# Hand-ordered drain for the fused bucket/tile software pipeline: `stages` stops at the last bucket, and each engine gets an explicit `ending` list

A Trainium2 kernel in raw Bass, reviewed for correctness before it was run.

## The reference

~~~python
import numpy as np
import jax
import jax.numpy as jnp
def _softmax(x, axis=-1):
    return jax.nn.softmax(x, axis=axis)
def _gelu(x):
    return jax.nn.gelu(x, approximate=True)
def _silu(x):
    return jax.nn.silu(x)
def _sigmoid(x):
    return jax.nn.sigmoid(x)
def _layernorm(x, axis=-1, eps=1e-05):
    m = jnp.mean(x, axis=axis, keepdims=True)
    v = jnp.var(x, axis=axis, keepdims=True)
    return (x - m) / jnp.sqrt(v + eps)
def _scatter_add(tgt, idx, src, axis=0):
    return tgt.at[idx].add(src)
def _segment_sum(src, seg, n):
    return jax.ops.segment_sum(src, seg, n)
kernel_name = 'mk_gnn_ffn_d1_gnn_r32_fc9f8d'
def setup_inputs(seed: int=0):
    np.random.seed(seed)
    _w = jnp.asarray
    def _rec_inputs():
        import jax
        import jax.numpy as jnp
        _gk = jax.random.key(seed)
        x = -0.000202 + 1 * jax.random.normal(jax.random.fold_in(_gk, 1), (3125, 256), jnp.float32)
        _s = jax.random.randint(jax.random.fold_in(_gk, 2), (25000,), 0, 3125, jnp.int32)
        _d = jax.random.randint(jax.random.fold_in(_gk, 3), (25000,), 0, 3125, jnp.int32)
        _loop = jnp.arange(3125, dtype=jnp.int32)
        src = jnp.concatenate([_s, _d, _loop])
        dst = jnp.concatenate([_d, _s, _loop])
        _o = jnp.argsort(dst, stable=True)
        src = src[_o]
        dst = dst[_o]
        edge_attr3_3x1 = 0.000555802 + 0.999374 * jax.random.normal(jax.random.fold_in(_gk, 12), (53125, 3, 1), jnp.float32)
        edge_attr3_5x1 = 0.0012042 + 1.00028 * jax.random.normal(jax.random.fold_in(_gk, 13), (53125, 5, 1), jnp.float32)
        edge_attr_64 = -8.62073e-06 + 0.999901 * jax.random.normal(jax.random.fold_in(_gk, 14), (53125, 64), jnp.float32)
        edge_weight1 = jax.random.uniform(jax.random.fold_in(_gk, 15), (53125, 1), jnp.float32, 0.0, 0.999998)
        return (x, src, dst, edge_attr3_3x1, edge_attr3_5x1, edge_attr_64, edge_weight1)
    x, src, dst, edge_attr3_3x1, edge_attr3_5x1, edge_attr_64, edge_weight1 = _rec_inputs()
    def _L0_gnn_setup():
        import jax, jax.numpy as jnp
        import numpy as np
        LN_EPS = 1e-05
        def _layernorm(x, g, b):
            m = jnp.mean(x, axis=-1, keepdims=True)
            v = jnp.var(x, axis=-1, keepdims=True)
            return (x - m) / jnp.sqrt(v + LN_EPS) * g + b
        key = jax.random.key(seed)
        ks = jax.random.split(key, 16)
        N, E, D, P = (25000, 15625, 256, 64)
        def rn(k, shape, scale=1.0):
            return jax.random.normal(k, shape, dtype=jnp.float32) * scale
        return {'x': rn(ks[0], (N, D)), 'rbf_r': rn(ks[1], (E, P)), 'factor_r': jax.random.uniform(ks[2], (E, 1), dtype=jnp.float32), 'sph_v0': rn(ks[3], (E, 5, 1)), 'sph_v1': rn(ks[4], (E, 3, 1)), 'W_down': rn(ks[5], (D, P), D ** (-0.5)), 'b_down': jnp.zeros((P,), jnp.float32), 'W_up0': rn(ks[6], (P, 2 * P), P ** (-0.5)), 'b_up0': jnp.zeros((2 * P,), jnp.float32), 'W_up1': rn(ks[7], (P, 2 * P), P ** (-0.5)), 'W_uph': rn(ks[8], (P, 2 * P), P ** (-0.5)), 'W_n1': rn(ks[9], (6 * P, D), (6 * P) ** (-0.5)), 'b_n1': jnp.zeros((D,), jnp.float32), 'ln_g': jnp.ones((D,), jnp.float32), 'ln_b': jnp.zeros((D,), jnp.float32), 'W_n2': rn(ks[10], (D, D), D ** (-0.5)), 'b_n2': jnp.zeros((D,), jnp.float32), 'j': jax.random.randint(ks[11], (E,), 0, N, dtype=jnp.int32), 'i': jax.random.randint(ks[12], (E,), 0, N, dtype=jnp.int32)}
    _L0_gnn_all = _L0_gnn_setup()
    _L0_gnn_in = {k: v for k, v in _L0_gnn_all.items() if k in ('W_down', 'b_down', 'W_up0', 'b_up0', 'W_up1', 'W_uph', 'W_n1', 'b_n1', 'ln_g', 'ln_b', 'W_n2', 'b_n2')}
    del _L0_gnn_all
    def _L0_ffn_setup():
        import jax, jax.numpy as jnp
        import numpy as np
        C = 256
        HID = 1024
        E = 8
        TEMP = 1.0
        key = jax.random.key(seed)
        ks = jax.random.split(key, 7)
        x = jax.random.normal(ks[0], (8, 512, C), dtype=jnp.float32)
        W1 = jax.random.normal(ks[1], (C, HID), dtype=jnp.float32) * 0.02
        b1 = jnp.zeros((HID,), dtype=jnp.float32)
        Wg = jax.random.normal(ks[2], (HID, E), dtype=jnp.float32) * 0.02
        bg = jnp.zeros((E,), dtype=jnp.float32)
        Wd = jax.random.normal(ks[3], (E, HID, C), dtype=jnp.float32) * 0.02
        bd = jnp.zeros((E, C), dtype=jnp.float32)
        return {'x': x, 'W1': W1, 'b1': b1, 'Wg': Wg, 'bg': bg, 'Wd': Wd, 'bd': bd}
    _L0_ffn_all = _L0_ffn_setup()
    _L0_ffn_in = {k: v for k, v in _L0_ffn_all.items() if k in ('W1', 'b1', 'Wg', 'bg', 'Wd', 'bd')}
    del _L0_ffn_all
    return {'x': x, 'src': src, 'dst': dst, 'edge_attr3_3x1': edge_attr3_3x1, 'edge_attr3_5x1': edge_attr3_5x1, 'edge_attr_64': edge_attr_64, 'edge_weight1': edge_weight1, 'L0_gnn_W_down': _L0_gnn_in['W_down'], 'L0_gnn_b_down': _L0_gnn_in['b_down'], 'L0_gnn_W_up0': _L0_gnn_in['W_up0'], 'L0_gnn_b_up0': _L0_gnn_in['b_up0'], 'L0_gnn_W_up1': _L0_gnn_in['W_up1'], 'L0_gnn_W_uph': _L0_gnn_in['W_uph'], 'L0_gnn_W_n1': _L0_gnn_in['W_n1'], 'L0_gnn_b_n1': _L0_gnn_in['b_n1'], 'L0_gnn_ln_g': _L0_gnn_in['ln_g'], 'L0_gnn_ln_b': _L0_gnn_in['ln_b'], 'L0_gnn_W_n2': _L0_gnn_in['W_n2'], 'L0_gnn_b_n2': _L0_gnn_in['b_n2'], 'L0_ffn_W1': _L0_ffn_in['W1'], 'L0_ffn_b1': _L0_ffn_in['b1'], 'L0_ffn_Wg': _L0_ffn_in['Wg'], 'L0_ffn_bg': _L0_ffn_in['bg'], 'L0_ffn_Wd': _L0_ffn_in['Wd'], 'L0_ffn_bd': _L0_ffn_in['bd']}
def reference(x, src, dst, edge_attr3_3x1, edge_attr3_5x1, edge_attr_64, edge_weight1, L0_gnn_W_down, L0_gnn_b_down, L0_gnn_W_up0, L0_gnn_b_up0, L0_gnn_W_up1, L0_gnn_W_uph, L0_gnn_W_n1, L0_gnn_b_n1, L0_gnn_ln_g, L0_gnn_ln_b, L0_gnn_W_n2, L0_gnn_b_n2, L0_ffn_W1, L0_ffn_b1, L0_ffn_Wg, L0_ffn_bg, L0_ffn_Wd, L0_ffn_bd):
    import jax
    import jax.numpy as jnp
    def _L0_gnn_ref(x, rbf_r, factor_r, sph_v0, sph_v1, W_down, b_down, W_up0, b_up0, W_up1, W_uph, W_n1, b_n1, ln_g, ln_b, W_n2, b_n2, j, i):
        import jax, jax.numpy as jnp
        import numpy as np
        LN_EPS = 1e-05
        def _layernorm(x, g, b):
            m = jnp.mean(x, axis=-1, keepdims=True)
            v = jnp.var(x, axis=-1, keepdims=True)
            return (x - m) / jnp.sqrt(v + LN_EPS) * g + b
        N = x.shape[0]
        _x = x @ W_down + b_down
        l0_pair = _x[j] * rbf_r * factor_r
        agg0 = jax.ops.segment_sum(l0_pair, i, num_segments=N)
        agg1 = jax.ops.segment_sum(l0_pair[:, None, :] * sph_v1, i, num_segments=N)
        aggh = jax.ops.segment_sum(l0_pair[:, None, :] * sph_v0, i, num_segments=N)
        l0_node = _x * agg0 @ W_up0 + b_up0
        l1_node = jnp.sum(jnp.square(_x[:, None, :] * agg1 @ W_up1), axis=1)
        lh_node = jnp.sum(jnp.square(_x[:, None, :] * aggh @ W_uph), axis=1)
        node = jnp.concatenate([l0_node, l1_node, lh_node], axis=-1)
        h = jax.nn.silu(_layernorm(node @ W_n1 + b_n1, ln_g, ln_b))
        return h @ W_n2 + b_n2 + x
    def _L0_ffn_ref(x, W1, b1, Wg, bg, Wd, bd):
        import jax, jax.numpy as jnp
        import numpy as np
        C = 256
        HID = 1024
        E = 8
        TEMP = 1.0
        orig_shape = x.shape
        xf = x.reshape(-1, orig_shape[-1])
        H = jax.nn.gelu(xf @ W1 + b1, approximate=False)
        probs = jax.nn.softmax((H @ Wg + bg) / TEMP, axis=-1)
        assign = jnp.argmax(probs, axis=-1)
        out = jnp.zeros_like(xf)
        for e in range(Wd.shape[0]):
            y = H @ Wd[e] + bd[e]
            sel = (assign == e)[:, None]
            out = out + jnp.where(sel, probs[:, e:e + 1] * y, 0.0)
        return out.reshape(orig_shape)
    x = x + _L0_gnn_ref(_layernorm(x, axis=-1), edge_attr_64, edge_weight1, edge_attr3_5x1, edge_attr3_3x1, L0_gnn_W_down, L0_gnn_b_down, L0_gnn_W_up0, L0_gnn_b_up0, L0_gnn_W_up1, L0_gnn_W_uph, L0_gnn_W_n1, L0_gnn_b_n1, L0_gnn_ln_g, L0_gnn_ln_b, L0_gnn_W_n2, L0_gnn_b_n2, dst, src)
    x = x + _L0_ffn_ref(_layernorm(x, axis=-1)[None], L0_ffn_W1, L0_ffn_b1, L0_ffn_Wg, L0_ffn_bg, L0_ffn_Wd, L0_ffn_bd)[0]
    return x
_drawn_inputs = setup_inputs
def setup_inputs(seed=0):
    import zlib
    import numpy as np
    out = dict(_drawn_inputs(seed))
    spreads = {'L0_gnn_b_down': (0.0, 0.1),
     'L0_gnn_b_up0': (0.0, 0.8),
     'L0_gnn_b_n1': (0.0, 0.8),
     'L0_gnn_ln_g': (1.0, 0.2),
     'L0_gnn_ln_b': (0.0, 0.284),
     'L0_gnn_b_n2': (0.0, 0.1),
     'L0_ffn_b1': (0.0, 0.8),
     'L0_ffn_bg': (0.0, 0.771),
     'L0_ffn_bd': (0.0, 0.8)}
    factors = {'L0_gnn_W_up0': 3.255, 'L0_ffn_W1': 5.499, 'L0_ffn_Wg': 6.137, 'L0_ffn_Wd': 6.776}
    for name, (base, spread) in spreads.items():
        noise = np.random.default_rng([zlib.crc32(name.encode()), seed]).standard_normal(out[name].shape)
        drawn = base * np.exp(spread * noise) if base else spread * noise
        out[name] = jnp.asarray(drawn.astype(out[name].dtype))
    for name, factor in factors.items():
        out[name] = (out[name] * factor).astype(out[name].dtype)
    return out
~~~

## The kernel before

This version passed the check below.

Parts that the change does not touch are left out, as marked.

~~~python
import concourse.bass as bass
from concourse import mybir
from contextlib import ExitStack
F32 = mybir.dt.float32
BF16 = mybir.dt.bfloat16
I32 = mybir.dt.int32
ALU = mybir.AluOpType
ACT = mybir.ActivationFunctionType
AX = mybir.AxisListType
N, D, P, E = 3125, 256, 64, 53125
HID, NE = 1024, 8
S3, S5 = 3, 5
PLANES = 1 + S3 + S5
LN_EPS = 1e-5
L = 128
NT = -(-N // L)
N_FULL = N // L * L
N_TAIL = N - N_FULL
W = 32
NB = -(-N // W)
NK = NB + 1
PAIRS = NB // 2
SLOTS = 5
CAP = SLOTS * L
COLS = E // L
E_TAIL = E - COLS * L
TILES = COLS + 1
CHUNK = 16
CHUNKS = TILES // CHUNK
GRP = 4
REC = P + PLANES + 2
R_FAC, R_DST, R_LOC = P, P + PLANES, P + PLANES + 1
ROWS = NB * CAP
MREC = 2 * D + 2
MSLOTS = (N - NE) // L + NE
MSURE = (MSLOTS - 4) // 4 * 4
TAG = 4096
HALF = HID // L // 2
RING, XRING = 8, 8
AHEAD = 6
RSQRT = float(0x5f3759df)
ZCOLS = 375
WORK = 10632
BW = PLANES * W
def gnn_moe(nc, x, src, dst, sph_b, sph_a, rbf, fac, w_down, b_down, w_up0, b_up0, w_up1, w_uph,
            w_n1, b_n1, ln_g, ln_b, w_n2, b_n2, w1, b1, wg, bg, wd, bd, out):
    ctx = ExitStack()
    with ctx:
        def sb(name, shape, dt=F32):
            return ctx.enter_context(nc.sbuf_tensor(name, shape, dt))
        def sem(name):
            return ctx.enter_context(nc.semaphore(name))
        table = nc.dram_tensor("pair_table", [NT * L, P], F32, kind="Internal").ap()
        srt = nc.dram_tensor("sorted_edges", [ROWS, REC], F32, kind="Internal").ap()
        msrt = nc.dram_tensor("sorted_tokens", [(MSLOTS + 1) * L, MREC], F32, kind="Internal").ap()
# ... lines 56 to 63 left out
        ring = []
        for n in range(RING):
            ring.append(arena[:, at:at + SLOTS * REC].rearrange("p (s r) -> p s r", r=REC))
            at += SLOTS * REC
# ... lines 68 to 186 left out
        posi = [sb(f"posi{n}", [L, CHUNK], I32) for n in range(2)]
        gidx = [sb(f"gidx{n}", [L, SLOTS], I32) for n in range(RING)]
        m1 = sb("m1", [L, NT])
        tok = sb("tok", [L, NT])
# ... lines 191 to 193 left out
        ps = [ctx.enter_context(nc.psum_tensor(f"bank{n}", [L, 512], F32)) for n in range(8)]
        names = """turns ld_idx ld_tail ld_x ld_edge ld_w ld_late zfill zfill_m zeros_set msets x_v place_v consts tbl_out v
            xn_ready xn_read xt_sb pr_ps pr_sb
            oh_ready rank_done rank_read base_ready flds_v flds_a pos_ready sum_in sum_ps spill_set
            g_ready oh_w pair_ready ohs_ready agg_ps agg_sb
            nx_ready up_ps up_sb red_sb n1_ps n1_read ln_v hid_v sil_in sil_out th_ps th_sb y_ps y_read
            xf_ready tx_ps tx_sb h_ps h_sb g_ps g_read
            ex_in ex_out ohx_ready rk_ps moe_rdy tok_out
            mt_ps mt_sb mh_ps mh_sb my_ps my_v my_sb
            sp_ld sp_ix sp_gx sp_v sp_in sp_ps sp_add sp_a sp_b""".split()
        s = {n: sem(n) for n in names}
        ld_rec = [sem(f"ld_rec{n}") for n in range(2)]
        scat = [sem(f"scat{n}") for n in range(2)]
        ld_ring = [sem(f"ld_ring{n}") for n in range(RING)]
        gath = [sem(f"gath{n}") for n in range(XRING)]
        ld_mr = [sem(f"ld_mr{n}") for n in range(4)]
        wr_y = [sem(f"wr_y{n}") for n in range(2)]
        def wait_apart(eng, sm, value):
            eng.wait_ge(sm, value)
            eng.sem_inc(s["turns"], 1)
        def main_cols(a):
            return a[0:COLS * L].rearrange("(p c) -> p c", p=L)
        def tiles(eng, n, body):
            with eng.Fori(0, n // 2) as i:
                body(2 * i, 0)
                body(2 * i + 1, 1)
            if n % 2:
                body(n - 1, 0)
        def buckets(eng, body):
            whole = (NB - AHEAD) // RING
            with eng.Fori(0, whole) as i:
                for j in range(RING):
                    body(i, j)
            for b in range(whole * RING, NB):
                body(b // RING, b % RING)
        def stages(eng, bucket, stage):
            def step(i, half):
                loop = not isinstance(i, int)
                for q in range(4):
                    if loop or 4 * (2 * i + half) + q < NB:
                        bucket(i, 4 * half + q)
                    for lag, run, *more in stage[q]:
                        if loop or 0 <= 2 * i + half - lag < NT + len(more):
                            run(2 * i + half - lag, (half - lag) % 2)
            for n_ in range(4):
                step(n_ // 2, n_ % 2)
            with eng.Fori(2, (NB - AHEAD) // RING) as i:
                step(i, 0)
                step(i, 1)
            for n_ in range((NB - AHEAD) // RING * 2, NT + 4):
                step(n_ // 2, n_ % 2)
        def choose(eng, fused, apart):
            eng.wait_ge(s["spill_set"], 1)
            full = eng.value_load(spill[0:1, 0:1], min_val=0, max_val=1)
            with eng.If(full):
                apart()
            with eng.Else():
                fused()
        def last_tiles(eng):
            used = [eng.value_load(kused[0:1, k:k + 1], min_val=0, max_val=1) for k in range(MSURE, MSLOTS)]
            def where(k, body):
                if k < MSURE:
                    body()
                elif k < MSLOTS:
                    with eng.If(used[k - MSURE]):
                        body()
            return where
        block = ctx.enter_context(nc.Block())
        @block.sync
        def _(sp):
            sp.dma_start(srci[:, 0:COLS], main_cols(src)).then_inc(s["ld_idx"], 16)
            sp.dma_start(dsti[:, 0:COLS], main_cols(dst)).then_inc(s["ld_idx"], 16)
            sp.dma_start(res[:, 0:NT - 1, :], x[0:N_FULL, :].rearrange("(t p) d -> p t d", p=L)).then_inc(s["ld_x"], 16)
            sp.wait_ge(s["msets"], 1)
            sp.dma_start(srci[0:E_TAIL, COLS:TILES], src[COLS * L:E].unsqueeze(1)).then_inc(s["ld_tail"], 16)
            sp.dma_start(dsti[0:E_TAIL, COLS:TILES], dst[COLS * L:E].unsqueeze(1)).then_inc(s["ld_tail"], 16)
            sp.dma_start(res[0:N_TAIL, NT - 1, :], x[N_FULL:N, :]).then_inc(s["ld_x"], 16)
            sp.dma_start(facs[:, 0:COLS], fac[0:COLS * L, :].rearrange("(p c) a -> p (c a)", p=L)).then_inc(s["ld_edge"], 16)
            sp.dma_start(sph3[:, 0:COLS, :], sph_a[0:COLS * L].rearrange("(p c) s a -> p c (s a)", p=L)).then_inc(s["ld_edge"], 16)
            sp.dma_start(sph5[:, 0:COLS, :], sph_b[0:COLS * L].rearrange("(p c) s a -> p c (s a)", p=L)).then_inc(s["ld_edge"], 16)
            sp.dma_start(facs[0:E_TAIL, COLS:TILES], fac[COLS * L:E, :]).then_inc(s["ld_edge"], 16)
            sp.dma_start(sph3[0:E_TAIL, COLS, :], sph_a[COLS * L:E].rearrange("p s a -> p (s a)")).then_inc(s["ld_edge"], 16)
            sp.dma_start(sph5[0:E_TAIL, COLS, :], sph_b[COLS * L:E].rearrange("p s a -> p (s a)")).then_inc(s["ld_edge"], 16)
            def load_chunk(i, par, c0, first=False, last=False):
                if not first:
                    sp.wait_ge(scat[par], CHUNK * 16 * i)
                rows = rbf[0:COLS * L, :].rearrange("(p c) f -> p c f", p=L)
# ... lines 281 to 283 left out
                else:
                    sp.dma_start(rec[par][:, CHUNK - 1:CHUNK, 0:P], rows[:, bass.ds(c0 + CHUNK - 1, 1), :]).then_inc(ld_rec[par], 16)
            load_chunk(0, 0, 0, first=True)
            load_chunk(0, 1, CHUNK, first=True)
            with sp.Fori(1, CHUNKS // 2 - 1) as i:
                load_chunk(i, 0, i * (2 * CHUNK))
                load_chunk(i, 1, i * (2 * CHUNK) + CHUNK)
            end = CHUNKS // 2 - 1
            load_chunk(end, 0, end * 2 * CHUNK)
            load_chunk(end, 1, end * 2 * CHUNK + CHUNK, last=True)
            for par in range(2):
                sp.wait_ge(scat[par], CHUNK * 16 * (CHUNKS // 2))
            by_bucket = srt.rearrange("(b p s) r -> b p s r", b=NB, s=SLOTS)
            def load_bucket(i, j):
                sp.wait_ge(s["pair_ready"], i * RING + j + 1)
                sp.dma_start(ring[j], by_bucket[bass.ds(i * RING + j, 1), :, :, :].rearrange("b p s r -> (b p) s r")).then_inc(ld_ring[j], 16)
            def spill_rows(c, tail=False):
                if not (isinstance(c, int) and c == 0):
# ... lines 302 to 307 left out
            def apart():
                buckets(sp, load_bucket)
                sp.wait_ge(s["pair_ready"], NB + RING)
                spill_rows(0)
                with sp.Fori(1, COLS) as c:
                    spill_rows(c)
                spill_rows(COLS, tail=True)
            choose(sp, lambda: buckets(sp, load_bucket), apart)
            sp.wait_ge(s["pair_ready"], NB + RING)
            sp.wait_ge(s["nx_ready"], NT)
            sp.dma_start(bd_sb, bd.rearrange("(a e) d -> a (e d)", a=1).broadcast_to([L, NE * D])).then_inc(s["ld_late"], 16)
# ... lines 319 to 329 left out
            for k in range(MSURE, MSLOTS):
                where(k, lambda: load_tile(k // 4, k % 4))
        @block.gpsimd
        def _(gp):
            gp.iota(keysf[:, :], pattern=[[1, NK]], base=0, channel_multiplier=0, allow_small_or_imprecise_dtypes=True).then_inc(s["consts"], 1)
            gp.iota(iota_w[:, :], pattern=[[1, W]], base=0, channel_multiplier=0, allow_small_or_imprecise_dtypes=True).then_inc(s["consts"], 1)
            gp.iota(e9[:, :], pattern=[[1, NE + 1]], base=0, channel_multiplier=0, allow_small_or_imprecise_dtypes=True).then_inc(s["consts"], 1)
            gp.iota(kio[:, :], pattern=[[1, MSLOTS]], base=0, channel_multiplier=0, allow_small_or_imprecise_dtypes=True).then_inc(s["consts"], 1)
            gp.iota(tok[:, :], pattern=[[L, NT]], base=0, channel_multiplier=1, allow_small_or_imprecise_dtypes=True).then_inc(s["consts"], 1)
            gp.memset(onesf[:, :], 1.0).then_inc(s["consts"], 1)
            gp.memset(ident[:, :], 0.0).then_inc(s["consts"], 1)
# ... lines 341 to 359 left out
            def gather(i, j):
                x_ = j % XRING
                wait_apart(gp, s["g_ready"], i * RING + j + 1)
                wait_apart(gp, s["pair_ready"], i * RING + j + 1 + RING - XRING)
                for c in range(SLOTS):
                    gp.indirect_dma_start(out=xg[x_][:, c, :], out_offset=None, in_=table[:, :],
# ... lines 366 to 374 left out
            gp.wait_ge(s["tbl_out"], 16)
            choose(gp, lambda: buckets(gp, gather), apart)
            gp.wait_ge(s["zfill_m"], 16)
            gp.wait_ge(s["moe_rdy"], 1)
# ... lines 379 to 395 left out
            for k in range(MSURE, MSLOTS):
                where(k, lambda: write_last(k))
        @block.scalar
        def _(act):
# ... lines 400 to 415 left out
            for o, a in loads:
                act.dma_start(o, a).then_inc(s["ld_w"], 16)
            act.dma_start(b1c[:, :], b1.rearrange("(j p) -> p j", p=L), allow_slow_non_contiguous=True).then_inc(s["ld_w"], 16)
            act.dma_start(w1_sb[:, :, :], w1.rearrange("(k p) h -> p k h", p=L)).then_inc(s["ld_w"], 16)
            for n_, k in (("xt_sb", 1), ("pr_sb", 1), ("agg_sb", 2), ("up_sb", 2), ("sil_out", 2), ("th_sb", 1), ("tx_sb", 1),
# ... lines 421 to 441 left out
            act.wait_ge(s["ld_edge"], 16 * 6)
            fields(0, 0, first=True)
            fields(0, 1, first=True)
            act.wait_ge(s["ld_w"], 16 * (len(loads) + 2))
            with act.Fori(1, CHUNKS // 2) as i:
                for par in range(2):
# ... lines 448 to 452 left out
            def indices(i, j):
                act.wait_ge(ld_ring[j], 16 * i + 16)
                act.wait_ge(s["pair_ready"], i * RING + j + 1)
                act.activation(gidx[j][:, :], ring[j][:, :, R_DST], ACT.Copy).then_inc(s["g_ready"], 1)
            def take_sums(i, j):
                ahead = j + AHEAD
                if not isinstance(i, int) or i * RING + ahead < NB:
                    indices(i + ahead // RING, ahead % RING)
                rows = slice(j % 2 * P, (j % 2 + 1) * P)
                act.wait_ge(s["agg_ps"], i * RING + j + 1 + 2)
                act.activation(agg[rows, bass.ds(i * (RING // 2) + j // 2, 1), :, :].rearrange("p q s w -> p (q s w)"),
                               ps[0][rows, 0:BW], ACT.Copy).then_inc(s["agg_sb"], 1)
            def squares(h):
                def run(t, par):
                    act.wait_ge(s["up_ps"], 2 * t + h + 1 + 4)
                    act.wait_ge(s["n1_ps"], t + 1)
                    act.activation(node[par][:, 0, :, h, :], ps[1][:, 0:2 * W].rearrange("p (q w) -> p q w", q=2),
                                   ACT.Identity, bias=bup[:, :])
                    act.activation(sq[par][:, h, 0:S3, :], ps[1][:, 2 * W:2 * W * (1 + S3)].rearrange("p (s n) -> p s n", s=S3), ACT.Square)
                    act.activation(sq[par][:, h, S3:S3 + S5, :], ps[2][:, 0:2 * W * S5].rearrange("p (s n) -> p s n", s=S5),
                                   ACT.Square).then_inc(s["up_sb"], 1)
                return run
            def silu(t, par):
                act.wait_ge(s["sil_in"], t + 1)
                act.wait_ge(s["th_ps"], t + 1)
                act.activation(hs[par], u[par], ACT.Silu).then_inc(s["sil_out"], 1)
            def turned_h(t, par):
                act.wait_ge(s["th_ps"], t + 1 + 2)
                act.activation(ht[par], ps[5][:, 0:D].rearrange("p (k n) -> p k n", k=2), ACT.Copy).then_inc(s["th_sb"], 1)
            def turned_x(t, par):
                act.wait_ge(s["tx_ps"], t + 1 + 2)
                act.activation(hx[par], ps[5][:, 0:D].rearrange("p (k n) -> p k n", k=2), ACT.Copy).then_inc(s["tx_sb"], 1)
            def gelus(bank, out_, lo):
                for m in range(HALF):
                    done = act.activation(out_[:, lo + m, :], ps[bank][:, m * L:(m + 1) * L], ACT.Gelu, bias=b1c[:, lo + m:lo + m + 1])
                return done
            def gelu(h):
                def run(t, par):
                    act.wait_ge(s["h_ps"], 2 * t + h + 1)
                    act.wait_ge(s["g_ps"], t + 1)
                    gelus(6 + h, hh[0], h * HALF).then_inc(s["h_sb"], 1)
                return run
            def fused():
                stages(act, take_sums, (((1, squares(0)), (3, turned_x)), ((1, squares(1)), (2, turned_h)),
                                        (), ((3, gelu(0)), (3, gelu(1)), (1, silu))))
            def apart():
                buckets(act, take_sums)
                act.wait_ge(s["sp_add"], TILES * PAIRS)
                def tile(t, par):
                    for run in (squares(0), squares(1), silu, turned_h, turned_x, gelu(0), gelu(1)):
                        run(t, par)
                tiles(act, NT, tile)
            for j in range(AHEAD):
                indices(0, j)
            act.dma_start(msrt.rearrange("(p a) r -> p (a r)", p=L).rearrange("p (n c) -> p n c", c=MREC // 2),
                          zeros[:, 0:MREC // 2].unsqueeze(1).broadcast_to([L, 2 * (MSLOTS + 1), MREC // 2])).then_inc(s["zfill_m"], 16)
            choose(act, fused, apart)
            act.wait_ge(s["ex_in"], 1)
            act.activation(le[:, :, :], le[:, :, :], ACT.Exp).then_inc(s["ex_out"], 1)
            def turned_m(t, par):
                act.wait_ge(s["mt_ps"], t + 1)
                act.activation(ht[par], ps[par][:, 0:D].rearrange("p (k n) -> p k n", k=2), ACT.Copy).then_inc(s["mt_sb"], 1)
            def gelu_m(t, par):
                act.wait_ge(s["mh_ps"], t + 1)
                act.wait_ge(s["my_ps"], t + 1)
                gelus(2 + 2 * par, hh2[par], 0)
                gelus(3 + 2 * par, hh2[par], HALF).then_inc(s["mh_sb"], 1)
            def both_m(t, par):
                gelu_m(t, par)
                turned_m(t + 1, 1 - par)
            turned_m(0, 0)
            tiles(act, MSURE - 2, both_m)
            where = last_tiles(act)
            for k in range(MSURE - 2, MSLOTS):
                where(k, lambda: gelu_m(k, k % 2))
                where(k + 1, lambda: turned_m(k + 1, (k + 1) % 2))
        @block.tensor
        def _(pe):
            for n_, k in (("xn_read", 2), ("agg_ps", 2), ("up_ps", 4), ("n1_ps", 2), ("th_ps", 2), ("tx_ps", 2), ("g_ps", 1), ("my_ps", 2)):
                pe.sem_inc(s[n_], k)
# ... lines 533 to 537 left out
            def proj(t, par):
# ... lines 539 to 545 left out
                for k in range(2):
                    nc.tensor.matmul(ps[2][:, 0:P], xnt[par][:, k, :], wdn[:, k, :], start=(k == 0), stop=False)
                nc.tensor.matmul(ps[2][:, 0:P], onesf[0:1, :], bdn_row[:, :], start=False, stop=True)
                for h in range(2):
                    for k in range(2):
# ... lines 551 to 555 left out
            pe.wait_ge(s["base_ready"], 1)
            nc.tensor.matmul(rank, onesf[0:1, :], base4, start=True, stop=True)
            def ranks(i, par):
                for q in range(CHUNK // GRP):
# ... lines 560 to 563 left out
                    for n_, m in ((0, uppb), (1, onesb), (2, onesb), (3, onesb), (4, lowb)):
                        done = nc.tensor.matmul(rank, m[:, :], onehot[:, bass.ds(g * GRP + n_, GRP), :].rearrange("p t k -> p (t k)"),
                                                start=False, stop=True, skip_group_check=True)
                    done.then_inc(s["rank_done"], 1)
            ranks(0, 0)
# ... lines 569 to 576 left out
            pe.wait_ge(s["sum_in"], 1)
            nc.tensor.matmul(ps[7][:, 0:1], onesf[:, :], mxo[:, :], start=True, stop=True).then_inc(s["sum_ps"], 1)
            def sums(i, j):
                o, b = j % 2, i * RING + j
                pe.wait_ge(s["pair_ready"], b + 1 + RING)
                pe.wait_ge(s["ohs_ready"], b + 1 + 2)
                pe.wait_ge(s["agg_sb"], b + 1)
# ... lines 584 to 586 left out
                done.then_inc(s["agg_ps"], 1)
            def up(h):
                def run(t, par):
                    pe.wait_ge(s["nx_ready"], t + 1)
                    pe.wait_ge(s["up_sb"], 2 * t + h + 2)
                    rows = slice(h * P, (h + 1) * P)
                    for bank, lo, k, a, n_ in ((1, 0, 0, 0, 1), (1, 1, 1, 1, S3), (2, 0, 2, 1 + S3, S5)):
                        done = nc.tensor.matmul(ps[bank][:, 2 * W * lo:2 * W * (lo + n_)], wup[rows, k, :],
                                                nx[par][rows, 2 * W * a:2 * W * (a + n_)], start=True, stop=True)
                    done.then_inc(s["up_ps"], 1)
                return run
            def n1(t, par, gates=3):
                pe.wait_ge(s["red_sb"], 2 * t + 2)
                pe.wait_ge(s["n1_read"], t + 1)
                pe.wait_ge(s["g_read"], t + 4 - gates)
                for k in range(3):
                    done = nc.tensor.matmul(ps[3][:, 0:D], node[par][:, k, :, :, :].rearrange("p q h w -> p (q h w)"),
                                            wn1[:, k, :], start=(k == 0), stop=(k == 2))
                done.then_inc(s["n1_ps"], 1)
            def turn_h(t, par):
                pe.wait_ge(s["sil_out"], t + 1 + 2)
                pe.wait_ge(s["tx_sb"], t + 1)
                turn(hs[par], 5).then_inc(s["th_ps"], 1)
            def n2(t, par):
                pe.wait_ge(s["th_sb"], t + 1 + 1)
                pe.wait_ge(s["y_read"], t + 1)
                for k in range(2):
                    done = nc.tensor.matmul(ps[4][:, 0:D], ht[par][:, k, :], wn2[:, k, :], start=(k == 0), stop=(k == 1))
                done.then_inc(s["y_ps"], 1)
            def hidden(out_, a, lo):
                for m in range(HALF):
                    for k in range(2):
                        done = nc.tensor.matmul(out_[:, m * L:(m + 1) * L], w1_sb[:, k, (lo + m) * L:(lo + m + 1) * L],
                                                a[:, k, :], start=(k == 0), stop=(k == 1))
                return done
            def turn_x(t, par):
                pe.wait_ge(s["xf_ready"], t + 1)
                pe.wait_ge(s["th_sb"], t + 1 + 1)
                turn(xf[par], 5).then_inc(s["tx_ps"], 1)
            def lift(h):
                def run(t, par):
                    pe.wait_ge(s["tx_sb"], t + 1 + 1)
                    pe.wait_ge(s["h_sb"], 2 * t + h + 1)
                    hidden(ps[6 + h], hx[par], h * HALF).then_inc(s["h_ps"], 1)
                return run
            def gate(t, par, ahead=2):
                pe.wait_ge(s["h_sb"], 2 * t + 2 + 2)
                pe.wait_ge(s["n1_read"], (min(t + ahead, NT - 1) if isinstance(t, int) else t + ahead) + 1 + 1)
                pe.wait_ge(s["g_read"], t + 3)
                for m in range(HID // L):
                    done = nc.tensor.matmul(ps[3][:, 0:NE], hh[0][:, m, :], wgs[:, m, :], start=(m == 0), stop=(m == HID // L - 1))
                done.then_inc(s["g_ps"], 1)
            def fused():
                stages(pe, sums, (((1, up(0)), (3, turn_x), (4, gate)), ((1, up(1)), (2, turn_h)),
                                  ((1, n1), (2, n2)), ((3, lift(0)), (3, lift(1)))))
            def spill_sums(c, q):
                n_ = c * PAIRS + q
                pe.wait_ge(s["sp_in"], n_ + 1)
                for h in range(2):
                    done = nc.tensor.matmul(ps[0][h * P:(h + 1) * P, 0:BW], sp_pair, sp_ohs[h].rearrange("p k w -> p (k w)"), start=True, stop=True)
                done.then_inc(s["sp_ps"], 1)
            def apart():
                buckets(pe, sums)
                with pe.Fori(0, TILES) as c:
                    with pe.Fori(0, PAIRS) as q:
                        spill_sums(c, q)
                def tile(t, par):
                    up(0)(t, par)
                    up(1)(t, par)
                    n1(t, par, gates=1)
                    turn_h(t, par)
                    n2(t, par)
                    turn_x(t, par)
                    lift(0)(t, par)
                    lift(1)(t, par)
                    gate(t, par, ahead=0)
                tiles(pe, NT, tile)
            choose(pe, fused, apart)
            pe.wait_ge(s["ld_late"], 16 * (1 + NE))
            pe.wait_ge(s["ohx_ready"], 1)
            cells = (NE + 1) * NT
            flat = ohx[:, :, :].rearrange("p e t -> p (e t)")
            nc.tensor.matmul(ps[6][:, 0:cells], lowf[:, :], flat, start=True, stop=True)
            nc.tensor.matmul(ps[7][:, 0:cells], onesf[:, :], flat, start=True, stop=True).then_inc(s["rk_ps"], 1)
            def turn_m(i, j):
                par, t = j % 2, i * 4 + j
                pe.wait_ge(ld_mr[j % 4], (i + j // 4) * 16 + 16)
                pe.wait_ge(s["mt_sb"], t + 1)
                turn(mr[j % 4], par).then_inc(s["mt_ps"], 1)
            def lift_m(i, j):
# ... lines 677 to 700 left out
            for k in range(MSURE - 4, MSLOTS):
                where(k + 1, lambda: lift_m(0, k + 1))
                where(k + 2, lambda: turn_m(0, k + 2))
                where(k, lambda: expert(0, k))
        @block.vector
        def _(dve):
# ... lines 707 to 712 left out
            dve.memset(zeros[:, :], 0.0).then_inc(s["zeros_set"], 1)
            dve.memset(srci[:, COLS:TILES], NB * W)
            dve.memset(dsti[:, COLS:TILES], 0)
            dve.memset(facs[:, COLS:TILES], 0.0)
# ... lines 717 to 721 left out
            dve.memset(mv2[:, :, :], 0.0)
            for n_, k in (("n1_read", 1), ("y_read", 1), ("g_read", 3), ("my_sb", 4), ("pair_ready", RING), ("ohs_ready", 2)):
                dve.sem_inc(s[n_], k)
            dve.wait_ge(s["consts"], 9)
# ... lines 726 to 810 left out
            done.then_inc(s["oh_ready"], 1)
            places(0, 0, first=True)
            places(0, 1, first=True)
            def norm_x(t, par):
                dve.wait_ge(s["xn_read"], t + 1)
# ... lines 816 to 827 left out
            norm_x(NT - 2, 1)
            places(CHUNKS // 2 - 1, 1, last=True)
            norm_x(NT - 1, 0)
            dve.tensor_reduce(mxo[:, :], ovr[:, :], AX.X, ALU.max).then_inc(s["sum_in"], 1)
# ... lines 832 to 837 left out
            def hot(i, j):
                o, b = j % 2, i * RING + j
                dve.wait_ge(s["ohs_ready"], b + 1)
                dve.wait_ge(ld_ring[j], 16 * i + 16)
# ... lines 842 to 845 left out
                dve.tensor_tensor(ohs[o], oh5[o].unsqueeze(2).broadcast_to([L, SLOTS, PLANES, W]),
                                  ring[j][:, :, R_FAC:R_FAC + PLANES].unsqueeze(3).broadcast_to([L, SLOTS, PLANES, W]),
                                  ALU.mult).then_inc(s["ohs_ready"], 1)
            def pairs(i, j):
                x_ = j % XRING
                dve.wait_ge(gath[x_], SLOTS * 16 * (i * (RING // XRING) + j // XRING + 1))
                dve.tensor_tensor(pair[j % 2], xg[x_], ring[j][:, :, 0:P], ALU.mult).then_inc(s["pair_ready"], 1)
                if not isinstance(i, int) or i * RING + j + 1 < NB:
                    hot(i + (j + 1) // RING, (j + 1) % RING)
            def pairx(t, par):
                last = 4 * t + 4
                dve.wait_ge(s["agg_sb"], (min(last, NB) if isinstance(t, int) else last) + 2)
                dve.wait_ge(s["up_ps"], 2 * t + 2)
                dve.tensor_tensor(nx[par].rearrange("p (s q w) -> p q s w", s=PLANES, q=2), agg[:, bass.ds(2 * t, 2), :, :],
                                  xT[:, bass.ds(2 * t, 2), :].unsqueeze(2).broadcast_to([L, 2, PLANES, W]), ALU.mult).then_inc(s["nx_ready"], 1)
            def norms(h):
                def run(t, par):
                    dve.wait_ge(s["up_sb"], 2 * t + h + 1 + 2)
                    for k, a, n_ in ((1, 0, S3), (2, S3, S5)):
                        done = dve.tensor_reduce(node[par][:, k, :, h, :], sq[par][:, h, a:a + n_, :].rearrange("p s (q w) -> p q w s", q=2), AX.X, ALU.add)
                    done.then_inc(s["red_sb"], 1)
                return run
            def layer_norms(n_, h, f):
                sm, k = s["ln_v"], 17 * n_
# ... lines 870 to 887 left out
                if not (h and f):
                    dve.sem_inc(sm, 1)
                wait_apart(dve, sm, k + 2)
                if h:
                    dve.bn_aggr(mv2[:, 0, :], st[0][:, :]).then_inc(sm, 1)
                if f:
                    dve.bn_aggr(mv2[:, 1, :], st[1][:, :]).then_inc(sm, 1)
                if not (h and f):
                    dve.sem_inc(sm, 1)
                dve.wait_ge(sm, k + 4)
                if h:
                    t, par = h
                    dve.scalar_tensor_tensor(u[par], u[par], mv2[:, 0, 0:1], gam[:, :], ALU.subtract, ALU.mult).then_inc(sm, 1)
                else:
                    dve.sem_inc(sm, 1)
                rsqrt(r2[:, :], v2[:, :], a2[:, :], mv2[:, :, 1], sm, k + 5)
                if h:
                    t, par = h
                    dve.scalar_tensor_tensor(u[par], u[par], r2[:, 0:1], bet[:, :], ALU.mult, ALU.add).then_inc(s["sil_in"], 1)
                if f:
                    t, par = f
                    dve.wait_ge(s["tx_ps"], t + 1)
                    dve.tensor_scalar(xf[par], row, mv2[:, 1, 0:1], r2[:, 1:2], ALU.subtract, ALU.mult).then_inc(s["xf_ready"], 1)
                    dve.tensor_scalar(hid[:, bass.ds(t, 1), :].rearrange("p a d -> p (a d)"), row, mv2[:, 1, 0:1], r2[:, 1:2],
                                      ALU.subtract, ALU.mult).then_inc(s["hid_v"], 1)
                    dve.wait_ge(s["hid_v"], t + 1)
                if h:
                    dve.wait_ge(s["sil_in"], h[0] + 1)
            def norm(t, par):
                layer_norms(t, (t, par) if not isinstance(t, int) or t < NT else None,
                            (t - 1, 1 - par) if not isinstance(t, int) or t > 0 else None)
            def take_g(t, par):
                dve.wait_ge(s["g_ps"], t + 1 + 1)
                dve.tensor_tensor(lg[:, bass.ds(t, 1), :], ps[3][:, 0:NE].unsqueeze(1), bgr[:, :].unsqueeze(1), ALU.add).then_inc(s["g_read"], 1)
            def fused():
                stages(dve, pairs, (((1, pairx),), ((1, norms(0)), (4, take_g)), ((1, norms(1)),), ((1, norm, True),)))
            def spill_tile(c):
                def col(a):
                    return a[:, bass.ds(c, 1)]
                dve.tensor_scalar(sp_idx[:, :], col(dstf), 1.0, None, ALU.mult).then_inc(s["sp_ix"], 1)
                dve.scalar_tensor_tensor(sp_fac[:, 0:1], col(ovr), 1.0 / (1 << 20), col(facs), ALU.mult, ALU.mult).then_inc(s["sp_v"], 1)
                dve.wait_ge(s["sp_v"], 3 * c + 1)
                dve.tensor_scalar(sp_fac[:, 1:1 + S3], sph3[:, bass.ds(c, 1), :].rearrange("p a s -> p (a s)"), sp_fac[:, 0:1], None, ALU.mult)
                dve.tensor_scalar(sp_fac[:, 1 + S3:PLANES], sph5[:, bass.ds(c, 1), :].rearrange("p a s -> p (a s)"), sp_fac[:, 0:1], None, ALU.mult)
                dve.tensor_scalar(sp_oh, iota_w[:, :], col(locf), None, ALU.is_equal).then_inc(s["sp_v"], 1)
                dve.wait_ge(s["sp_v"], 3 * c + 2)
                dve.wait_ge(s["sp_ld"], 16 * c + 16)
                dve.wait_ge(s["sp_gx"], 16 * c + 16)
                dve.tensor_tensor(sp_pair, sp_x, sp_rbf, ALU.mult).then_inc(s["sp_v"], 1)
                wait_apart(dve, s["sp_v"], 3 * c + 3)
                with dve.Fori(0, PAIRS) as q:
                    n_ = c * PAIRS + q
                    for h in range(2):
                        done = dve.tensor_tensor(sp_eq[h][:, :], col(keyf), keysf[:, bass.ds(2 * q + h, 1)], ALU.is_equal)
                    done.then_inc(s["sp_a"], 1)
                    dve.wait_ge(s["sp_a"], n_ + 1)
                    for h in range(2):
                        done = dve.tensor_scalar(sp_key[h], sp_oh, sp_eq[h][:, :], None, ALU.mult)
                    done.then_inc(s["sp_b"], 1)
                    dve.wait_ge(s["sp_b"], n_ + 1)
                    for h in range(2):
                        done = dve.tensor_tensor(sp_ohs[h], sp_key[h].unsqueeze(1).broadcast_to([L, PLANES, W]),
                                                 sp_fac.unsqueeze(2).broadcast_to([L, PLANES, W]), ALU.mult)
                    done.then_inc(s["sp_in"], 1)
                    dve.wait_ge(s["sp_ps"], n_ + 1)
                    row = agg[:, bass.ds(q, 1), :, :].rearrange("p q s w -> p (q s w)")
                    dve.tensor_tensor(row, row, ps[0][:, 0:BW], ALU.add).then_inc(s["sp_add"], 1)
                    dve.wait_ge(s["sp_add"], n_ + 1)
            def apart():
                buckets(dve, pairs)
                dve.wait_ge(s["agg_sb"], NB + 2)
                dve.wait_ge(s["pair_ready"], NB + RING)
                with dve.Fori(0, TILES) as c:
                    spill_tile(c)
                def tile(t, par):
                    for run in (pairx, norms(0), norms(1)):
                        run(t, par)
                    layer_norms(2 * t, (t, par), None)
                    layer_norms(2 * t + 1, None, (t, par))
                    take_g(t, par)
                tiles(dve, NT, tile)
            hot(0, 0)
# ... lines 970 to 1062 left out
            for j in range(4):
                finish(0, j, first=True)
            with dve.Fori(1, MSURE // 4) as i:
                for j in range(4):
                    finish(i, j)
            where = last_tiles(dve)
            for k in range(MSURE, MSLOTS):
                where(k, lambda: finish(k // 4, k % 4))
_INS = ["x", "src", "dst", "edge_attr3_5x1", "edge_attr3_3x1", "edge_attr_64", "edge_weight1",
        "L0_gnn_W_down", "L0_gnn_b_down", "L0_gnn_W_up0", "L0_gnn_b_up0", "L0_gnn_W_up1", "L0_gnn_W_uph",
        "L0_gnn_W_n1", "L0_gnn_b_n1", "L0_gnn_ln_g", "L0_gnn_ln_b", "L0_gnn_W_n2", "L0_gnn_b_n2",
        "L0_ffn_W1", "L0_ffn_b1", "L0_ffn_Wg", "L0_ffn_bg", "L0_ffn_Wd", "L0_ffn_bd"]
def kernel(**inputs):
# ... lines 1076 to 1081 left out
    for name in _INS:
        a = _np.ascontiguousarray(inputs[name])
        arrays[f"in_{name}"] = a
        args.append(nc.dram_tensor(f"in_{name}", a.shape, _mybir.dt.from_np(a.dtype), kind="ExternalInput").ap())
    args.append(nc.dram_tensor("out_x", (N, D), _mybir.dt.float32, kind="ExternalOutput").ap())
# ... lines 1087 to 1090 left out
~~~

## The change

The fused path interleaves edge-bucket aggregation with the per-tile node stages, and used to drain by running four more generic steps past the last tile. This version ends the generic steps after the two buckets of the last partial tile. It then gives ACT, PE and DVE an explicit list of the remaining stage calls, packed more tightly so that the last tiles' matmuls, norms and gelus start as soon as their inputs exist. The bank-3 guards of the reordered `n1` and `gate` are adapted through `gates=4` and `ahead=3`.

~~~diff
--- before.py
+++ after.py
@@ -225,24 +225,26 @@
                 for j in range(RING):
                     body(i, j)
             for b in range(whole * RING, NB):
                 body(b // RING, b % RING)
-        def stages(eng, bucket, stage):
-            def step(i, half):
+        def stages(eng, bucket, stage, ending):
+            def step(i, half, part=4):
                 loop = not isinstance(i, int)
-                for q in range(4):
-                    if loop or 4 * (2 * i + half) + q < NB:
-                        bucket(i, 4 * half + q)
-                    for lag, run, *more in stage[q]:
-                        if loop or 0 <= 2 * i + half - lag < NT + len(more):
+                for q in range(part):
+                    bucket(i, 4 * half + q)
+                    for lag, run in stage[q]:
+                        if loop or 0 <= 2 * i + half - lag < NT:
                             run(2 * i + half - lag, (half - lag) % 2)
             for n_ in range(4):
                 step(n_ // 2, n_ % 2)
             with eng.Fori(2, (NB - AHEAD) // RING) as i:
                 step(i, 0)
                 step(i, 1)
-            for n_ in range((NB - AHEAD) // RING * 2, NT + 4):
+            for n_ in range((NB - AHEAD) // RING * 2, NT - 1):
                 step(n_ // 2, n_ % 2)
+            step((NT - 1) // 2, (NT - 1) % 2, part=NB - 4 * (NT - 1))
+            for run, t in ending:
+                run(t, t % 2)
         def choose(eng, fused, apart):
             eng.wait_ge(s["spill_set"], 1)
             full = eng.value_load(spill[0:1, 0:1], min_val=0, max_val=1)
             with eng.If(full):
@@ -493,9 +495,13 @@
                     gelus(6 + h, hh[0], h * HALF).then_inc(s["h_sb"], 1)
                 return run
             def fused():
                 stages(act, take_sums, (((1, squares(0)), (3, turned_x)), ((1, squares(1)), (2, turned_h)),
-                                        (), ((3, gelu(0)), (3, gelu(1)), (1, silu))))
+                                        (), ((3, gelu(0)), (3, gelu(1)), (1, silu))),
+                       [(squares(0), NT - 1), (squares(1), NT - 1), (gelu(0), NT - 4), (gelu(1), NT - 4), (silu, NT - 2),
+                        (turned_x, NT - 3), (turned_h, NT - 2), (gelu(0), NT - 3), (gelu(1), NT - 3), (silu, NT - 1),
+                        (turned_x, NT - 2), (turned_h, NT - 1), (gelu(0), NT - 2), (gelu(1), NT - 2),
+                        (turned_x, NT - 1), (gelu(0), NT - 1), (gelu(1), NT - 1)])
             def apart():
                 buckets(act, take_sums)
                 act.wait_ge(s["sp_add"], TILES * PAIRS)
                 def tile(t, par):
@@ -637,9 +643,14 @@
                     done = nc.tensor.matmul(ps[3][:, 0:NE], hh[0][:, m, :], wgs[:, m, :], start=(m == 0), stop=(m == HID // L - 1))
                 done.then_inc(s["g_ps"], 1)
             def fused():
                 stages(pe, sums, (((1, up(0)), (3, turn_x), (4, gate)), ((1, up(1)), (2, turn_h)),
-                                  ((1, n1), (2, n2)), ((3, lift(0)), (3, lift(1)))))
+                                  ((1, n1), (2, n2)), ((3, lift(0)), (3, lift(1)))),
+                       [(n1, NT - 2), (n2, NT - 3), (up(0), NT - 1), (up(1), NT - 1), (lift(0), NT - 4), (lift(1), NT - 4),
+                        (lambda t, par: n1(t, par, gates=4), NT - 1), (turn_x, NT - 3), (lambda t, par: gate(t, par, ahead=3), NT - 4),
+                        (turn_h, NT - 2), (n2, NT - 2), (lift(0), NT - 3), (lift(1), NT - 3),
+                        (turn_x, NT - 2), (gate, NT - 3), (turn_h, NT - 1), (n2, NT - 1), (lift(0), NT - 2), (lift(1), NT - 2),
+                        (turn_x, NT - 1), (gate, NT - 2), (lift(0), NT - 1), (lift(1), NT - 1), (gate, NT - 1)])
             def spill_sums(c, q):
                 n_ = c * PAIRS + q
                 pe.wait_ge(s["sp_in"], n_ + 1)
                 for h in range(2):
@@ -919,9 +930,11 @@
             def take_g(t, par):
                 dve.wait_ge(s["g_ps"], t + 1 + 1)
                 dve.tensor_tensor(lg[:, bass.ds(t, 1), :], ps[3][:, 0:NE].unsqueeze(1), bgr[:, :].unsqueeze(1), ALU.add).then_inc(s["g_read"], 1)
             def fused():
-                stages(dve, pairs, (((1, pairx),), ((1, norms(0)), (4, take_g)), ((1, norms(1)),), ((1, norm, True),)))
+                stages(dve, pairs, (((1, pairx),), ((1, norms(0)), (4, take_g)), ((1, norms(1)),), ((1, norm),)),
+                       [(norms(1), NT - 2), (pairx, NT - 1), (norm, NT - 2), (norms(0), NT - 1), (norms(1), NT - 1),
+                        (take_g, NT - 4), (norm, NT - 1), (take_g, NT - 3), (norm, NT), (take_g, NT - 2), (take_g, NT - 1)])
             def spill_tile(c):
                 def col(a):
                     return a[:, bass.ds(c, 1)]
                 dve.tensor_scalar(sp_idx[:, :], col(dstf), 1.0, None, ALU.mult).then_inc(s["sp_ix"], 1)
~~~

## The check

The check is the build for the chip, then a run in the instruction-level simulator with its race detector on. The run must end, and the outputs must be finite and agree with the reference within bounds. The ways it can end:

A. it passes
B. a data race: two accesses to the same memory (SBUF, PSUM or DRAM) that nothing orders, a PSUM bank conflict among them
C. a semaphore race: a wait that different increments can meet, or an increment or clear that is not ordered with a wait and can change what the wait sees
D. deadlock or hang: instructions wait on each other for ever, whether the build finds the cycle, the simulator stops, or the run times out
E. NaN or inf turns up in an output or on the way
F. wrong values: finite, but they differ from the reference by more than the check allows
G. a read of memory that was never written or still holds another tile's data, or an access out of bounds
H. the build refuses the kernel: no space, an operand or instruction that the hardware rules do not allow, or a check of the builder such as low-precision accumulation
I. the chip stops the program with an error

## The review, before the run

**Numbers.** NT = 25, NB = 98, RING = 8, AHEAD = 6. Generic steps now cover n = 0..3, the loop n = 4..21, then 22 and 23. A final `step(12, 0, part=2)` covers buckets 96 and 97. All 98 buckets are visited, and dropping the `< NB` test is safe.

**Coverage of the endings.** After the partial step 24, each engine owes the following:
- ACT owes squares 24, gelu 21–24, silu 23–24, turned_x 22–24 and turned_h 23–24.
- PE owes up 24, n1 23–24, n2 22–24, lift 21–24, turn_x 22–24, turn_h 23–24 and gate 21–24.
- DVE owes norms(1) 23, pairx 24, norms 24, norm 23–25 and take_g 21–24.

Each list holds exactly these calls once. The parity `t % 2` agrees with `(half - lag) % 2`. `norm(25)` still gives `h = None, f = (24, 0)`.

**Buffers, found safe.**
- `nx`: `pairx(24)` waits `up_ps >= 50`, which is 4 + 46, so up(1)(22) has read `nx[0]`. Its `agg_sb` wait is 100, which is all 98 sums plus 2.
- `node` and `sq`: `squares(0)(24)` waits `n1_ps >= 25`, so n1(22) is done.
- Banks 1 and 2: up(0)(24) waits `up_sb >= 50` (squares(1)(23)). up(1)(24) waits for squares(0)(24).
- Bank 5: turn_x(22) waits `th_sb >= 24` (turned_h(22)). turn_h(23) waits `tx_sb >= 24` (turned_x(22)).
- `ht` and `hx`: turn_h(24) follows n2(22) on PE, and turn_x(24) follows lift(22).
- `hh[0]`: gelu(t) waits `g_ps >= t + 1`, which means gate(t-1).

**Bank 3, shared by `n1` and `gate`; this deserves the least trust.** PE now runs n1(23), then n1(24, gates=4), then gate(21, ahead=3).
- n1(23) waits `g_read >= 24`, that is 3 + 21, so take_g(20) is done. It also waits `n1_read >= 24`, so norm(22) is done. Both are met.
- n1(24) with `gates=4` also needs `g_read >= 24`. It needs `n1_read >= 25`, meaning norm(23) has read the bank. DVE reaches norm(23) without needing n1(24), so this is met.
- gate(21, ahead=3) waits on `pe.wait_ge(s["n1_read"], (min(t + ahead, NT - 1) ...) + 1 + 1)`, which is 24 + 2 = 26.

`n1_read` starts at 1 and rises once per tile, where the layer norm takes `ps[3]`. That body is elided, but n1's wait of t+1 and the apart path's `ahead=0` wait of t+2 fix the count. The value 26 therefore requires norm(24). The wait is needed for correctness, because gate(21) would otherwise overwrite columns of n1(24)'s unread result.

The DVE list reads `(norms(1), NT - 1), (take_g, NT - 4), (norm, NT - 1)`, so take_g(21) stands before norm(24). take_g(21) waits `g_ps >= 23`. With the initial 1, that means 22 gates are done, which includes gate(21).

The cycle is closed:
- PE stops in gate(21) with `n1_read` at 25, waiting for 26.
- DVE stops in take_g(21) with `g_ps` at 22, waiting for 23.
- The increment PE needs comes from norm(24), later in DVE's own in-order stream.
- The increment DVE needs comes from the gate on which PE is stopped.
- ACT gets as far as turned_x(22), then waits in turned_h(23) for turn_h(23), which sits behind gate(21) on PE.

Nothing else increments either semaphore. The old drain avoided this: gate(21) ran at step 25 before n1(24), and waited only for norm(23).

**Is this path executed?** `choose` takes `fused` unless a bucket exceeds CAP = 640. A bucket holds about 544 edges with a deviation near 22.5, so 640 is about 4.3 sigma away. Over 98 buckets the overflow path has roughly a 0.1% chance, so fused runs.

**Other kinds of failure.** Each pipeline semaphore examined has one producing engine, so no new ambiguous waits appear. Operands, shapes and dtypes are unchanged, so the build rules and numerics are as before. The late weight loads are released by `nx_ready >= NT`, which now comes slightly earlier. Part of their overlay is elided, leaving a small race risk.

Chances: A 3%, B 2%, C 1%, D 92%, E 0.3%, F 1%, G 0.3%, H 0.3%, I 0.1%.

Forecast: D

## The result

The version deadlocked.

~~~text
DeadlockException: Deadlock detected!
simulate(): machine quiescent with 7 timeline(s) still parked — deadlock:
  core 0 I-1366: parked on SemWait { wait: SyncWait { sync_type: semaphore, id: 162, ant_name: Some("moe_rdy"), wait_mode: sem_ge_imm, wait_value: Some(1), wait_reg: None }, receive_overhead_ns: 8 }
  core 0 I-2566: parked on SemWait { wait: SyncWait { sync_type: semaphore, id: 147, ant_name: Some("th_ps"), wait_mode: sem_ge_imm, wait_value: Some(26), wait_reg: None }, receive_overhead_ns: 8 }
  core 0 I-2568: parked on DeviceAcquire { device: Engine { engine: Activation, component: WAIT_STAGE }, role: OTHER, parts: DeviceParts { mask: 65535, mode: 0 } }
  core 0 I-348: parked on SemWait { wait: SyncWait { sync_type: semaphore, id: 163, ant_name: Some("tok_out"), wait_mode: sem_ge_imm, wait_value: Some(400), wait_reg: None }, receive_overhead_ns: 0 }
  core 0 I-4501: parked on SemWait { wait: SyncWait { sync_type: semaphore, id: 142, ant_name: Some("n1_read"), wait_mode: sem_ge_imm, wait_value: Some(26), wait_reg: None }, receive_overhead_ns: 12 }
  core 0 I-8221: parked on SemWait { wait: SyncWait { sync_type: semaphore, id: 156, ant_name: Some("g_ps"), wait_mode: sem_ge_imm, wait_value: Some(23), wait_reg: None }, receive_overhead_ns: 7 }
  core 0 I-8223: parked on DeviceAcquire { device: Engine { engine: DVE, component: WAIT_STAGE }, role: OTHER, parts: DeviceParts { mask: 65535, mode: 0 } }
  Core 0: DVE waits for PE, PE waits for DVE.
  The program has branches, so an instruction said to be still to come may never run.
  Core 0: DVE is stuck at I-8221 (TensorTensor, kernel.py:932): g_ps (Sem156) is 22 and must be >= 23. PE I-4509 (Matmult, kernel.py:643) would add 1, but comes 8 instructions after I-4501, where PE is stuck; 3 more instructions would add to it.
  Core 0: PE is stuck at I-4501 (EventSemaphore, just before kernel.py:643): n1_read (Sem142) is 25 and must be >= 26. DVE I-8224 (TensorTensor, kernel.py:885) would add 1, but comes 2 instructions after I-8221, where DVE is stuck.
  Core 0: ACT is stuck at I-2566 (Activation, kernel.py:483): th_ps (Sem147) is 25 and must be >= 26. PE I-4513 (Matmult, kernel.py:542) would add 1, but comes 11 instructions after I-4501, where PE is stuck; 1 more instruction would add to it.
  Core 0: PL is stuck at I-1366 (RegisterMove, just before kernel.py:382): moe_rdy (Sem162) is 0 and must be >= 1. DVE I-8381 (TensorCopy, kernel.py:1061) would add 1, but comes 91 instructions after I-8221, where DVE is stuck.
[cut]
~~~

## The repair

A later version passed the same check. Against the failing version:

~~~diff
--- before.py
+++ after.py
@@ -927,19 +927,19 @@
             def norm(t, par):
                 layer_norms(t, (t, par) if not isinstance(t, int) or t < NT else None,
                             (t - 1, 1 - par) if not isinstance(t, int) or t > 0 else None)
             def take_g(t, par):
                 dve.wait_ge(s["g_ps"], t + 1 + 1)
                 dve.tensor_tensor(lg[:, bass.ds(t, 1), :], ps[3][:, 0:NE].unsqueeze(1), bgr[:, :].unsqueeze(1), ALU.add).then_inc(s["g_read"], 1)
             def fused():
                 stages(dve, pairs, (((1, pairx),), ((1, norms(0)), (4, take_g)), ((1, norms(1)),), ((1, norm),)),
                        [(norms(1), NT - 2), (pairx, NT - 1), (norm, NT - 2), (norms(0), NT - 1), (norms(1), NT - 1),
-                        (take_g, NT - 4), (norm, NT - 1), (take_g, NT - 3), (norm, NT), (take_g, NT - 2), (take_g, NT - 1)])
+                        (norm, NT - 1), (take_g, NT - 4), (take_g, NT - 3), (norm, NT), (take_g, NT - 2), (take_g, NT - 1)])
             def spill_tile(c):
                 def col(a):
                     return a[:, bass.ds(c, 1)]
                 dve.tensor_scalar(sp_idx[:, :], col(dstf), 1.0, None, ALU.mult).then_inc(s["sp_ix"], 1)
                 dve.scalar_tensor_tensor(sp_fac[:, 0:1], col(ovr), 1.0 / (1 << 20), col(facs), ALU.mult, ALU.mult).then_inc(s["sp_v"], 1)
                 dve.wait_ge(s["sp_v"], 3 * c + 1)
                 dve.tensor_scalar(sp_fac[:, 1:1 + S3], sph3[:, bass.ds(c, 1), :].rearrange("p a s -> p (a s)"), sp_fac[:, 0:1], None, ALU.mult)
                 dve.tensor_scalar(sp_fac[:, 1 + S3:PLANES], sph5[:, bass.ds(c, 1), :].rearrange("p a s -> p (a s)"), sp_fac[:, 0:1], None, ALU.mult)
                 dve.tensor_scalar(sp_oh, iota_w[:, :], col(locf), None, ALU.is_equal).then_inc(s["sp_v"], 1)
~~~

## Why

**The lines.** The change put gate(21) on PE and take_g(21) and norm(24) on DVE in an order that cannot be satisfied.

On PE the ending reads `(lambda t, par: n1(t, par, gates=4), NT - 1), (turn_x, NT - 3), (lambda t, par: gate(t, par, ahead=3), NT - 4),`. That is n1(24), turn_x(22), gate(21).

On DVE it reads `(take_g, NT - 4), (norm, NT - 1)`. That is take_g(21), then norm(24).

**The arithmetic.** `gate` waits `n1_read` for `min(t + ahead, NT - 1) + 1 + 1`. For t = 21 and ahead = 3 this is 26. `n1_read` starts at 1, so 26 means the n1 results of tiles 0 to 24 have all been read. The last of these reads belongs to norm(24).

`take_g` waits `g_ps` for `t + 1 + 1`, which is 23 for t = 21. `g_ps` also starts at 1, so 23 means gates 0 to 21 have finished.

**The order of events.**
1. PE runs n1(24), because the report leaves it at a later point. It then reaches gate(21) with `n1_read` at 25.
2. DVE finishes norm(23) and norms(24) and comes to take_g(21) with `g_ps` at 22.
3. In DVE's code, the waiter take_g(21) (I-8221) stands before the holder of PE's increment (I-8224, in norm(24)).
4. In PE's code, the waiter gate(21) at I-4501 stands before its own last matmul (I-4509), which holds DVE's increment.

Each engine therefore waits for an increment that stands behind the other engine's wait.

The value 22 for `g_ps` also excludes gate(22), whose default wait is 26 too. It shows that the fused path ran, since in `apart` a wait of 26 belongs to gate(24).

ACT's stop follows from this. `th_ps >= 26` is turned_h(23), and turn_h(23) stands after gate(21) on PE. The tool ties PL's wait on `moe_rdy` to a later DVE instruction.

**The repair.** One line changes: `(norm, NT - 1)` moves ahead of `(take_g, NT - 4)`. Norm(24) needs n1(24), which PE issues before gate(21). It raises `n1_read` to 26, gate(21) runs, and its increment brings `g_ps` to 23 for take_g(21).

Norm(24) also normalises tile 23, whose n2 stands behind gate(21) on PE. The order holds only if the n1 read comes before the wait for that result within `layer_norms`. Those lines are left out above, but the report puts I-8224 two instructions after the stuck one, and the repaired version passed.

This is a cure. No wait was removed or lowered, so gate(21) still cannot overwrite bank 3 before n1(24) has been read, and the passing run had the race detector on. The rewritten `stages`, the ACT list, the PE list, `gates=4` and `ahead=3` all stay in the passing version. They were not faulty in themselves, although `ahead=3` made the dependence on norm(24) binding.

**Not settled.** A repair on PE, with gate(21) before n1(24) and the old `gates` and `ahead`, looks consistent with the old drain but was not run.

## On a chip

It would hang on a chip as well: both waits are real semaphore waits on in-order streams, and the instructions still to come that add to either semaphore stand behind the two stops. This rests on the code and on the Trainium skill's "Debugging Trainium Hangs", which names unsatisfiable semaphore waits as a cause of kernel hangs. No chip run is shown.

## The review in hindsight

The review was right, and the report repeats its numbers: `n1_read` at 25 against 26, `g_ps` at 22 against 23, and ACT waiting in turned_h(23). The deciding step was to turn `ahead=3` into "24 + 2 = 26", to name norm(24) as the source of that increment, and then to look where norm(24) stands in DVE's list.

It also separated the wait from the order. It said that the wait of gate(21) is needed to protect n1(24)'s unread result, which is why reordering DVE is a proper repair and lowering the wait would not be. The count for `n1_read` was recovered from the visible waits although the increment itself is in lines left out. The review shows no real flaw.

## What to carry to other kernels

When one engine's order in a software pipeline is rewritten by hand, take each wait that was changed with it, compute its value with the starting increments, and name the call that supplies the last increment. Then find that call in the other engine's list and check that nothing before it waits for something behind the first wait. Where two producers on one engine write the same PSUM columns and each waits until the other's result has been read, swapping them reverses the order in which the reading engine must take the results, so check that both lists change together.
